# A change to a kernel

A Trainium2 kernel in Tile. Each change is traced through the code before it is run; then its result is given, and at the end why.

## The inputs

From the reference program:

~~~python
kernel_name = 'mk_adaln_d1_jaxref_r4_69b49a'
~~~

The reference program's inputs, by name, type and shape:

~~~text
L0_attn_out: float32 [4, 2048, 256]
L0_attn_Ww: float32 [256, 256]
L0_attn_Wr: float32 [256, 256]
L0_attn_decay: float32 [4]
L0_attn_log_alpha: float32 [4]
L0_ffn_w1_w: float32 [1024, 256]
L0_ffn_w1_s: float32 [1024]
L0_ffn_w2_w: float32 [1024, 256]
L0_ffn_w2_s: float32 [1024]
L0_ffn_h1_w: float32 [1024, 1024]
L0_ffn_h1_s: float32 [1024]
L0_ffn_h2_w: float32 [1024, 1024]
L0_ffn_h2_s: float32 [1024]
L0_ffn_w3_w: float32 [256, 1024]
L0_ffn_w3_s: float32 [256]
L0_c: float32 [4, 256]
L0_wmod: float32 [256, 1536]
~~~

## The kernel

This version passes the check below. Parts that the changes do not touch are left out, as marked.

~~~python
from contextlib import ExitStack, contextmanager
import numpy as np
import concourse.bass as bass
import concourse.tile as tile
from concourse import mybir
from concourse._compat import with_exitstack
F32 = mybir.dt.float32
FR = mybir.dt.float32r
BF = mybir.dt.bfloat16
U16 = mybir.dt.uint16
I32 = mybir.dt.int32
AF = mybir.ActivationFunctionType
ALU = mybir.AluOpType
AX = mybir.AxisListType
PSUM = bass.MemoryType.PSUM
DRAM = bass.MemoryType.DRAM
P = 128
C = 64
K = 32
IDENT = 0
KEPT = 128
DIFF, STRICT, PROW, TAIL = (KEPT + n for n in (0, 64, 128, 192))
NCONST = KEPT + 193
def constants():
    i = np.arange(P)
    t = (i % C)[:, None]
    col = np.arange(C)[None, :]
    out = np.zeros((P, NCONST), np.float32)
    out[:, IDENT:IDENT + P] = np.eye(P)
    out[:, DIFF:DIFF + C] = np.maximum(col - t, 0)
    out[:, STRICT:STRICT + C] = col > t
    out[:, PROW:PROW + C] = np.arange(C)
    out[:, TAIL] = C - 1 - i % C
    return out
def over(ap, dim, n):
    shape = list(ap.shape)
    shape.insert(dim, n)
    return ap.unsqueeze(dim).to_broadcast(shape)
class Engine:
    def __init__(self, eng):
        self.eng, self.last = eng, None
    def __getattr__(self, name):
        make = getattr(self.eng, name)
        def call(*args, **kwargs):
            made = make(*args, **kwargs)
            self.last = made.ins
            return made
        return call
@with_exitstack
def adaln_block_kernel(ctx: ExitStack, tc: tile.TileContext, x_in, ww, wr, decay, log_alpha, w1, w2, h1, h2, w3, scol,
                       s3, c_t, wmod, consts, out):
    nc = tc.nc
    B, T, D = x_in.shape
    H = decay.shape[0]
    HID = w1.shape[1]
    NK, NH = D // P, HID // P
    NS = T // C
    NP = NS // 2
    N = 2 * B * C
    EPS = 1e-5
    pe, dve, act, pool, sp = (Engine(e) for e in (nc.tensor, nc.vector, nc.scalar, nc.gpsimd, nc.sync))
    engines = (pe, dve, act, pool, sp)
    @contextmanager
    def stage():
        with ExitStack() as stack:
            for e in engines:
                if e.last is not None:
                    stack.enter_context(tc.issue_after(e.last))
            yield
    cp = ctx.enter_context(tc.tile_pool(name="const", bufs=1))
    ps2 = ctx.enter_context(tc.tile_pool(name="ps2", bufs=2, space=PSUM))
    ps1 = ctx.enter_context(tc.tile_pool(name="ps1", bufs=1, space=PSUM))
    pf = ctx.enter_context(tc.tile_pool(name="pf", bufs=3, space=PSUM))
    dp = ctx.enter_context(tc.tile_pool(name="dram", bufs=1, space=DRAM))
    kept = cp.tile([P, KEPT], F32, name="kept")
    ident = kept[:, IDENT:IDENT + P]
    wwT = cp.tile([P, NK, D], F32, name="wwT")
    wrT = cp.tile([P, 2, NK, D], F32, name="wrT")
    sc = cp.tile([P, 4, NH], F32, name="sc")
    LT = cp.tile([P, 4, C], F32, name="LT")
    NLT = cp.tile([P, 4, C], F32, name="NLT")
    gpT = cp.tile([P, 2, C], F32, name="gpT")
    gtail = cp.tile([P, H], F32, name="gtail")
    gC = cp.tile([P, 2], F32, name="gC")
    mod = cp.tile([P, 6, 2, D], F32, name="mod")
    half = cp.tile([P, 8], F32, name="half")
    SA, CA, GA, SB, CB, GB = range(6)
    fw1 = cp.tile([P, NK, HID], FR, name="fw1")
    fw2 = cp.tile([P, NK, HID], FR, name="fw2")
    fw3 = cp.tile([P, NH, D], FR, name="fw3")
    flag = cp.tile([1, 1], I32, name="flag")
    ys = [cp.tile([P, 2, D], F32, name=f"y{n}") for n in range(6)]
    rks = [cp.tile([P, 2, D], F32, name=f"rk{n}") for n in range(2)]
    keys = [cp.tile([P, 2, 2, 2, C + 1], F32, name=f"keys{n}") for n in range(2)]
    vs = [cp.tile([P, 2, D], F32, name=f"v{n}") for n in range(2)]
    rkgs = [cp.tile([P, 2, 2, 2, C], F32, name=f"rkg{n}") for n in range(2)]
    xn0 = rkgs[0].rearrange("q p n b t -> q (p n b t)").rearrange("q (n d) -> q n d", n=2)
    wkgs = [cp.tile([P, 2, D], F32, name=f"wkg{n}") for n in range(2)]
    hid = cp.tile([P, 2, D], F32, name="hid")
    IT = cp.tile([P, 2, 8, C], F32, name="IT")
    E = cp.tile([P, 2, 8, C], F32, name="E")
    S = cp.tile([P, 2, 4, C], F32, name="S")
    U = cp.tile([P, K, K], F32, name="U")
    Z = cp.tile([P, 16, K], F32, name="Z")
    Dm = cp.tile([P, 2, 8, K], F32, name="Dm")
    firsts = xn0, Dm.rearrange("q s u i -> q (s u i)").rearrange("q (n d) -> q n d", n=2)
    d1 = dp.tile([4, 2, 8, K, K], F32, name="d1")
    d2 = dp.tile([K, 4, 2, 8, K], F32, name="d2")
    fhs = [dp.tile([NH, P, NH, P], F32, name=f"fh{n}") for n in range(2)]
    dve.memset(half, -0.5)
    pool.memset(keys[0], 0.0)
    pool.memset(S, 0.0)
    pool.memset(wkgs[0], 0.0)
    ap = ctx.enter_context(tc.tile_pool(name="att", bufs=1))
    st = ctx.enter_context(tc.tile_pool(name="stats", bufs=2))
    def move(out, in_):
        sp.dma_start(out=out, in_=in_)
    def heads(t):
        return t.rearrange("q n (a d) -> q (n a) d", d=C)
    def load(s):
        for b in range(2):
            move(out=ys[s % 6][C * b:C * b + C], in_=x_in[b::2, s * C:(s + 1) * C, :].rearrange("q t d -> t q d"))
    def moments(s, tag="bs"):
        x = ys[s % 6]
        mv = st.tile([P, 2, 2], F32, tag="mv" + tag, name="mv", bufs=2)
        for n in range(2):
            bs = st.tile([P, 6], F32, tag="bs", name="bs")
            dve.bn_stats(bs, x[:, n, :])
            dve.bn_aggr(mv[:, n, :], bs)
        rs = st.tile([P, 2], F32, tag="rs" + tag, name="rs", bufs=2)
        dve.tensor_scalar(rs, mv[:, :, 1], EPS, None, ALU.add)
        pool.tensor_tensor(rs, rs, half[:, 0:2], ALU.pow)
        return mv, rs
    def modulated(to, s, got, shift, scale):
        x, (mv, rs) = ys[s % 6], got
        for n in range(2):
            dve.scalar_tensor_tensor(to[:, n, :], x[:, n, :], mv[:, n, 0:1], mod[:, scale, n, :], ALU.subtract, ALU.mult)
        for n in range(2):
            dve.scalar_tensor_tensor(to[:, n, :], to[:, n, :], rs[:, n:n + 1], mod[:, shift, n, :], ALU.mult, ALU.add)
    def local_hidden(s, hid, got):
        modulated(hid, s, got, SA, CA)
    def local_squares(hid):
        sq = ap.tile([P, 2, D], F32, tag="xn", name="sq")
        act.activation(sq, hid, AF.Square)
        return sq
    def local_sizes(sq):
        rn = st.tile([P, 8], F32, tag="rn", name="rn")
        dve.tensor_reduce(rn, heads(sq), AX.X, ALU.add)
        dve.tensor_scalar(rn, rn, 1e-24, None, ALU.max)
        pool.tensor_tensor(rn, rn, half, ALU.pow)
        return rn
    def local_units(s, hid, rn):
        pool.tensor_tensor(heads(rks[s % 2]), heads(hid), over(rn, 2, C), ALU.mult)
    def local_residual(s, hid):
        x = ys[s % 6]
        t = ap.tile([P, 2, D], F32, tag="tmp", name="gh")
        pool.tensor_tensor(t, hid, mod[:, GA], ALU.mult)
        pool.tensor_tensor(x, x, t, ALU.add)
    def local_keys(s, hid):
        key, rk = keys[s % 2], rks[s % 2]
        tp = ps2.tile([P, 2, 2, 2, P], F32, tag="a2", name="tp")
        for a, src in enumerate((hid, rk)):
            for p in range(2):
                for n in range(2):
                    pe.transpose(tp[:, a, p, n, :], src[:, n, p * P:(p + 1) * P], ident)
        k4, old = (t.rearrange("q p n b t -> q (p n b) t") for t in (key, keys[1 - s % 2]))
        if s > 0:
            act.copy(k4[:, :, 0:1], old[:, :, C:C + 1])
        act.copy(k4[:, :, 1:C + 1], tp[:, 1].rearrange("q p n (b t) -> q (p n b) t", t=C))
        hT = ap.tile([P, 2, 2, P], F32, tag="hT", name="hT")
        act.copy(hT[:, :, 0, :], tp[:, 0, :, 0, :])
        act.copy(hT[:, :, 1, :].rearrange("q p (b t) -> q p b t", t=C)[:, :, ::-1, :],
                 tp[:, 0, :, 1, :].rearrange("q p (b t) -> q p b t", t=C))
        return hT
    def local_reads(s):
        pool.tensor_tensor(rkgs[s % 2].rearrange("q p n b t -> q p (n b) t"),
                           keys[s % 2].rearrange("q p n b t -> q p (n b) t")[:, :, :, 1:C + 1], over(gpT, 2, 4), ALU.mult)
    def local_shift(s):
        rk, wkg = rks[s % 2], wkgs[s % 2]
        for b in range(2):
            if s > 0:
                move(out=wkg[C * b:C * b + 1], in_=rks[1 - s % 2][C * b + C - 1:C * b + C])
            move(out=wkg[C * b + 1:C * b + C], in_=rk[C * b:C * b + C - 1])
    def local_writes(s):
        w4 = wkgs[s % 2].rearrange("q n (a d) -> q n a d", d=C)
        pool.tensor_tensor(w4, w4, over(over(gtail, 1, 2), 3, C), ALU.mult)
    def local_values(s, hT):
        vp = ps1.tile([P, 2, D], F32, tag="a1", name="vp")
        for n in range(2):
            for k in range(NK):
                pe.matmul(vp[:, n, :], lhsT=hT[:, k, n, :], rhs=wwT[:, k, :], start=k == 0, stop=k == NK - 1)
        act.copy(vs[s % 2], vp)
    def local_grams(s, now=True):
        i, key = s % 2, keys[s % 2]
        G = ps2.tile([P, 2, 2, 256], F32, tag="a2", name="G")
# ... lines 196 to 203 left out
        def mask(m):
            to, at_, by = ((E, 0, NLT), (IT, 1, LT))[m]
            dve.tensor_tensor(to[:, i].rearrange("q (a n) t -> q a n t", n=2), g4[:, :, :, at_:at_ + C], over(by, 2, 2),
                              ALU.mult)
        if now:
            mask(0)
            mask(1)
        return mask
    def local_begin():
        for b in range(2):
            for k in range(2):
                r = slice(C * b + K * k, C * b + K * k + K)
                move(out=d1[2 * b + k].rearrange("s u j i -> j (s u) i"),
                     in_=E.rearrange("q s u i -> q (s u) i")[r, :, K * k:K * k + K])
        for g in range(2):
            move(out=U[C * g:C * g + C], in_=d1.rearrange("x s u j i -> (x s u) j i"))
        pool.memset(Z, 0.0)
        diag = Z.rearrange("q c i -> q (c i)")
        for g in range(2):
            pool.memset(diag[C * g:C * g + C, g::K + 2], 1.0)
    def local_inverse(j):
        n, w = j // 2 + 1, K - 1 - j
        t = ap.tile([P, 16, K], F32, tag="zt", name="zt")
        dve.tensor_tensor(t[:, 0:n, 0:w], Z[:, 0:n, j:j + 1].to_broadcast([P, n, w]), over(U[:, j, j + 1:K], 1, n),
                          ALU.mult)
        dve.tensor_tensor(Z[:, 0:n, j + 1:K], Z[:, 0:n, j + 1:K], t[:, 0:n, 0:w], ALU.add)
    def local_blocks():
        dst = d2.rearrange("(c g) x s u i -> g (x s u) c i", g=2)
        for g in range(2):
            move(out=dst[g], in_=Z[C * g:C * g + C])
        E4 = E.rearrange("q s (a n) i -> q (s a) n i", n=2)
        for b in range(2):
            for k in range(2):
                for n in range(2):
                    r = slice(C * (b ^ n) + K * k, C * (b ^ n) + K * k + K)
                    move(out=E4[r, :, n, K * k:K * k + K],
                         in_=d2[:, 2 * b + k].rearrange("j s (a n) i -> j (s a) n i", n=2)[:, :, n, :])
    def local_diagonal():
        E4, D4 = (t.rearrange("q s (a n) i -> q (s a) n i", n=2) for t in (E, Dm))
        dve.transpose(D4[:, :, 0, :], E4[:, :, 0, 0:K])
        for b in range(2):
            dve.transpose(D4[C * b:C * b + K, :, 1, :], E4[C * (1 - b):C * (1 - b) + K, :, 1, 0:K])
    def local_merge1():
        yp = ps2.tile([P, 2, 512], F32, tag="a2", name="yp")
        for i in range(2):
            for u in range(8):
                for b in range(2):
                    a, e, n, m = C * b, C * (b ^ u % 2), u % 2, (4 * i + u // 2) * K
                    pe.matmul(yp[e + K:e + C, n, m:m + K], lhsT=E[a:a + K, i, u, K:C], rhs=Dm[a:a + K, i, u, :],
                              start=True, stop=True)
        Y = ap.tile([P, 2, 8, K], F32, tag="zt", name="Y")
        for b in range(2):
            r = slice(C * b + K, C * b + C)
            act.copy(Y.rearrange("q s (a n) i -> q n (s a) i", n=2)[r],
                     yp[r, :, 0:8 * K].rearrange("q n (a i) -> q n a i", i=K))
        return Y
    def local_merge2(Y):
        ep = ps1.tile([P, 2, 8, K], F32, tag="a1", name="ep")
        for i in range(2):
            for u in range(8):
                for b in range(2):
                    a = C * b
                    pe.matmul(ep[a:a + K, i, u, :], lhsT=Y[a + K:a + C, i, u, :], rhs=E[a + K:a + C, i, u, K:C],
                              start=True, stop=True)
        for b in range(2):
            r = slice(C * b, C * b + K)
            act.copy(E[r, :, :, K:C], ep[r])
    UNITS = [(p, n, h, b) for p in range(2) for n in range(2) for h in range(2) for b in range(2)]
    BY_NH = [(p, n, h, b) for p in range(2) for b in range(2) for n in range(2) for h in range(2)]
    BY_NB = [(p, n, h, b) for p in range(2) for h in range(2) for n in range(2) for b in (1, 0)]
    def at(p, h):
        return slice(P * p + C * h, P * p + C * h + C)
    def rec_state(s):
        key, rkg, v = keys[s % 2], rkgs[s % 2], vs[s % 2]
        R = ps2.tile([P, 2, 512], F32, tag="a2", name="R")
        O = ps2.tile([P, 2, 512], F32, tag="a2", name="O")
        for p, n, h, b in UNITS:
            r, m = slice(C * h, C * h + C), (2 * n + p) * C
            e = C * (b ^ n)
            pe.matmul(R[e:e + C, h, m:m + C], lhsT=key[r, p, n, b, 0:C], rhs=S[r, b, 2 * p + n, :], start=True, stop=True)
        for p, n, h, b in BY_NH:
            r, o, m = slice(C * h, C * h + C), C * (h ^ n), (2 * p + b) * C
            pe.matmul(O[o:o + C, n, m:m + C], lhsT=S[r, b, 2 * p + n, :], rhs=rkg[r, p, n, b, :], start=True, stop=True)
        by = "q n (p h e) -> q h (n p) e"
        dve.tensor_tensor(v.rearrange(by, p=2, h=2), v.rearrange(by, p=2, h=2),
                          R[:, :, 0:256].rearrange("q h (m e) -> q h m e", e=C), ALU.subtract)
        oT = ap.tile([P, 4, 2, C], F32, tag="oT", name="oT", bufs=2)
        act.copy(oT.rearrange("q (p n) b t -> q n p (b t)", n=2), O[:, :, 0:256].rearrange("q n (p c) -> q n p c", p=2))
        return oT
    def rec_values(s):
        v = vs[s % 2]
        V = ps2.tile([P, 2, 512], F32, tag="a2", name="V")
        for p, n, h, b in BY_NB:
            q, e, u = slice(C * b, C * b + C), C * (b ^ n), 4 * h + 2 * p + n
            pe.matmul(V[q, n, at(p, h)], lhsT=E[e:e + C, s % 2, u, :], rhs=v[e:e + C, n, at(p, h)], start=True, stop=True)
        vn = ap.tile([P, 2, D], F32, tag="vn", name="vn")
        act.copy(vn, V[:, :, 0:D])
        return vn
    def rec_update(s, vn, oT):
        wkg = wkgs[s % 2]
        new = ps2.tile([P, 2, 2, 256], F32, tag="a2", name="new")
        OI, SS = new[:, :, 0, :], new[:, :, 1, :]
# ... lines 306 to 312 left out
        for p in range(2):
            m = slice(2 * p, 2 * p + 2)
            dve.scalar_tensor_tensor(S[:, :, m, :].rearrange("q b m e -> q b (m e)"),
                                     S[:, :, m, :].rearrange("q b m e -> q b (m e)"), gC[:, p:p + 1],
                                     SS[:, :, p * P:(p + 1) * P], ALU.mult, ALU.add)
        new4 = OI.rearrange("q b (m t) -> q m b t", t=C)
        if oT is None:
            oT = ap.tile([P, 4, 2, C], F32, tag="oT", name="oT", bufs=2)
# ... lines 321 to 324 left out
    def rec_out(s, oT):
        ap_ = ps1.tile([P, 2, D], F32, tag="a1", name="ap_")
        for n in range(2):
            for p in range(2):
                pe.matmul(ap_[:, n, :], lhsT=oT[:, 2 * p + n].rearrange("q b t -> q (b t)"), rhs=wrT[:, n, p, :],
                          start=p == 0, stop=p == 1)
        return ap_
    def rec_gain(s, ap_, eng=pool):
        y = ys[s % 6]
        t = ap.tile([P, 2, D], F32, tag="ga", name="ga")
        dve.tensor_tensor(t, ap_, mod[:, GA], ALU.mult)
        eng.tensor_tensor(y, y, t, ALU.add)
    def split(to, a, eng=None):
        act.copy(to[0], a)
        (eng or dve).tensor_tensor(to[1], a, to[0].bitcast(F32), ALU.subtract)
    def ffn_norm(s, got, xn=None):
        xn = ap.tile([P, 2, D], F32, tag="xn", name="xn") if xn is None else xn
        modulated(xn, s, got, SB, CB)
        return xn
    def ffn_turn(s, xn, hs, exact):
        tp = ps1.tile([P, NK, 2, P], F32, tag="a1", name="tpf")
        for k in range(NK):
            for n in range(2):
                pe.transpose(tp[:, k, n, :], xn[:, n, k * P:(k + 1) * P], ident)
        half_ = slice(s % 2 * B * C, (s % 2 + 1) * B * C)
        tp = tp.rearrange("q k n t -> q k (n t)")
        if exact:
            split([hs[:, :, 0, half_], hs[:, :, 1, half_]], tp)
        else:
            act.copy(hs[:, :, 0, half_], tp)
    class Ffn:
        GATED, GELU, LAST = 16, 64, 8
        UNITS = GATED + GELU + LAST
        def __init__(self, g, hs, fp, exact):
            self.g, self.a, self.fp, self.exact = g, hs, fp, exact
            self.parts = 2 if exact else 1
            self.next, self.new, self.coming, self.todo, self.lower, self.at = None, [], [], None, [], 0
        def run(self):
            for n, _ in enumerate(self.fractions()):
                while self.lower and self.lower[0][0] <= n:
                    self.lower.pop(0)[1]()
                self.at = n + 1
                yield
        def fractions(self):
            for o in range(NH):
                yield from self.gated(o)
            for layer in range(2):
                for o in range(NH):
                    yield from self.hidden(layer, o)
            yield from self.last()
        def cost(self, n):
            if n < self.GATED:
                got = (0.75, 0.7 if n == self.GATED - 1 else 0) if n % 2 else (0, 1.3)
            elif n < self.GATED + self.GELU:
                got = (0.75 if n % 4 == 1 else 0, 1.8 if n % 4 == 3 else 0)
            else:
                got = (0.75 if n == self.GATED + self.GELU + 1 or n >= self.UNITS - 3 and n % 2 else 0, 0)
            return 0.92, *got
        def boundary(self, n):
            left = -(n + 1 - self.GATED) % 32
            return 0.92 * left if n >= self.GATED - 4 and 0 < left < 4 else None
        def ring(self, k):
            return self.fp.tile([P, k, P], FR if self.exact else F32, tag="w", name="w", bufs=3)
        def fetch(self, src, o):
            t = self.ring(src.shape[0] // P)
            nc.sync.dma_start(out=t, in_=src[:, o:o + P].rearrange("(k p) o -> p k o", p=P))
            return t
        def acts(self, o):
            if o == 0:
                self.next = self.fp.tile([P, NH, self.parts, N], FR if self.exact else F32, tag="act", name="act")
            to = self.next[:, o, 0, :]
            if self.exact:
                to = self.fp.tile([P, N], F32, tag="raw", name="raw", bufs=4)
            return to
        def done(self, o, to, eng=dve, wait=0):
            if self.exact:
                high, low = (self.next[:, o, n, :] for n in range(2))
                act.copy(high, to)
                self.lower.append((self.at + wait, lambda: eng.tensor_tensor(low, to, high.bitcast(F32), ALU.subtract)))
            if o == NH - 1:
                self.a = self.next
        def product(self, ps, w, units):
            count = w.shape[1] * self.parts
            for m in range(count):
                k, i = divmod(m, self.parts)
                pe.matmul(ps, lhsT=w[:, k, :], rhs=self.a[:, k, i, :], start=m == 0, stop=m == count - 1)
                if (m + 1) * units % count == 0 and m < count - 1:
                    yield
        def gated(self, o):
            pair = []
            for w, src in ((fw1, w1), (fw2, w2)):
                ps = pf.tile([P, N], F32, tag="f", name="ps1")
                w = w[:, :, o * P:o * P + P] if self.exact else self.fetch(src, o * P)
                yield from self.product(ps, w, 1)
                pair.append(ps)
                if len(pair) == 1:
                    to = self.acts(o)
                    act.activation(to, ps, AF.Silu, scale=sc[:, 0, o:o + 1])
                    if self.todo:
                        self.done(*self.todo)
                    yield
            dve.scalar_tensor_tensor(to, pair[1], sc[:, 1, o:o + 1], to, ALU.mult, ALU.mult)
            self.todo = o, to, pool
            if o == NH - 1:
                self.done(o, to, wait=2)
# ... lines 430 to 432 left out
        def stream(self, m):
            if self.exact and m < 2 * NH:
                w = self.ring(NH)
                self.coming.append(w)
                act.dma_start(out=w.bitcast(F32), in_=fhs[m // NH][m % NH])
        def hidden(self, layer, o):
            ps = pf.tile([P, N], F32, tag="f", name="ps2")
            w = self.coming.pop(0) if self.exact else self.fetch((h1, h2)[layer], o * P)
            yield from self.product(ps, w, 4)
            to = self.acts(o)
            act.activation(to, ps, AF.Gelu, scale=sc[:, 2 + layer, o:o + 1])
            self.done(o, to, wait=2)
            self.stream(layer * NH + o + 3)
            yield
        def last(self):
            ps = [pf.tile([P, 2, D], F32, tag="f", name="ps3") for i in range(2)]
            most, count = (NH - 1) * self.parts, NH * self.parts
            def some(i, n, ms):
                at_ = slice((2 * i + n) * P, (2 * i + n + 1) * P)
                for d in (0,) if self.exact else range(0, D, P):
                    w = fw3 if self.exact else self.fetch(w3, d)
                    for m in ms if self.exact else range(count):
                        k, j = divmod(m, self.parts)
                        pe.matmul(ps[i][:, n, d:d + w.shape[2]], lhsT=self.a[:, k, j, at_], rhs=w[:, k, :],
                                  start=m == 0, stop=m == count - 1)
            for i in range(2):
                if self.exact:
                    some(i, 0, range(most))
                yield
                yield
            for i in range(2):
                some(i, 0, range(most, count))
                some(i, 1, range(count))
                t = ap.tile([P, 2, D], F32, tag="gb", name="gb")
                dve.tensor_tensor(t, ps[i], mod[:, GB], ALU.mult)
                self.new.append((2 * self.g + i, t))
                if self.g == NP - 1:
                    self.store(dve)
                yield
                yield
        def store(self, eng):
            s, t = self.new.pop(0)
            y = ys[s % 6]
            eng.tensor_tensor(y, y, t, ALU.add)
            for b in range(2):
                rows = out[b::2, s * C:(s + 1) * C, :].rearrange("q t d -> t q d")
                move(out=rows, in_=y[C * b:C * b + C])
    with tc.tile_pool(name="setup", bufs=1) as su:
        wmv = wmod.rearrange("(k p) o -> p k o", p=P)
        wm = [su.tile([P, NK, 2 * D], F32, name=f"wm{n}") for n in range(3)]
        act.dma_start(out=wm[0], in_=wmv[:, :, 0:2 * D])
        cT = su.tile([P, NK, B], F32, name="cT")
        move(out=cT, in_=c_t.rearrange("(k p) b -> p k b", p=P))
        dec = su.tile([P, 2, H], F32, name="dec")
        move(out=dec[:, 0, :], in_=decay.partition_broadcast(P))
        load(0)
        load(1)
        sk = su.tile([P, NCONST - KEPT], F32, name="sk")
        move(out=sk, in_=consts[:, KEPT:NCONST])
        move(out=kept, in_=consts[:, 0:KEPT])
        move(out=dec[:, 1, :], in_=log_alpha.partition_broadcast(P))
        load(2)
        move(out=wwT, in_=ww.rearrange("(k p) o -> p k o", p=P))
        parts = [(t, w, k) for t, w in ((fw1, w1), (fw2, w2)) for k in range(NK)]
        parts += [(fw3, w3, k) for k in range(0, NH, 4)] + [(fhs[n], w, k) for n, w in enumerate((h1, h2)) for k in range(NH)]
        staged, seen, known, gone = [], [], [], []
        def fetch(count):
            for n in range(count):
                t = su.tile([P, HID], F32, tag="st", name="st", bufs=14)
                _, w, k = parts[len(staged)]
                staged.append(t)
                k2 = HID // w.shape[1]
                act.dma_start(out=t.rearrange("q (k o) -> q k o", k=k2),
                              in_=w[P * k:P * (k + k2), :].rearrange("(k p) o -> p k o", p=P))
        bad = pf.tile([1, 512], F32, tag="f", name="bad")
        ones = su.tile([P, 1], BF, name="ones")
        dve.memset(ones, 1.0)
        def look(count):
            for n in range(len(seen), len(seen) + count):
                with stage():
                    low = su.tile([P, HID], BF, tag="low", name="low", bufs=3)
                    act.copy(low, staged[n].bitcast(U16).rearrange("q (o e) -> q o e", e=2)[:, :, 0])
                seen.append(low)
                if len(seen) - len(known) == 3:
                    counted()
        def counted():
            while len(known) < len(seen):
                n = len(known)
                known.append(n)
                with stage():
                    for m in range(2):
                        pe.matmul(bad, lhsT=ones, rhs=seen[n][:, 512 * m:512 * m + 512], start=n == 0 and m == 0,
                                  stop=n == len(parts) - 1 and m == 1)
        def keep(count):
            for n in range(count):
                at_ = 6 + len(gone)
                to, w, k = parts[at_]
                gone.append(at_)
                with stage():
                    act.dma_start(out=to[:, :, k, :].rearrange("o p c -> p o c"),
                                  in_=staged[at_].rearrange("q (o c) -> q o c", c=P))
        def part(at_, n):
            return sk[:, at_ - KEPT:at_ - KEPT + n]
        sg = su.tile([P, NK * B + H], F32, name="sg")
        gam = sg[:, NK * B:]
        act.activation(sg[:, 0:NK * B], cT.rearrange("q k b -> q (k b)"), AF.Sigmoid)
        act.activation(gam, dec[:, 0, :], AF.Sigmoid)
        scT = su.tile([P, NK, B], F32, name="scT")
        dve.tensor_tensor(scT.rearrange("q k b -> q (k b)"), cT.rearrange("q k b -> q (k b)"), sg[:, 0:NK * B], ALU.mult)
        scb = su.tile([P, NK, B, C], F32, name="scb")
        dve.tensor_copy(scb, over(scT, 3, C))
        with stage():
            fetch(12)
        lg = su.tile([P, H], F32, name="lg")
        with stage():
            act.activation(lg, gam, AF.Ln)
        def rows(n, k):
            return scb[:, k, 2 * n:2 * n + 2, :].rearrange("q b t -> q (b t)")
        def modulation(j):
            got = []
            for n in range(2):
                ps = pf.tile([P, 2, D], F32, tag="f", name="ps_mod")
                for k in range(NK):
                    pe.matmul(ps, lhsT=rows(n, k), rhs=wm[j][:, k, :], start=k == 0, stop=k == NK - 1)
                got.append(ps)
            return got
        with stage():
            got = [moments(0), moments(1)]
            for n, ps in enumerate(modulation(0)):
                dve.tensor_copy(mod[:, SA, n, :], ps[:, 0, :])
                dve.tensor_scalar(mod[:, CA, n, :], ps[:, 1, :], 1.0, None, ALU.add)
            lgc = su.tile([P, 2], F32, name="lgc")
            for h in range(2):
                r = slice(C * h, C * h + C)
                act.copy(lgc[r, :], lg[r, :].rearrange("q (p h) -> q h p", h=2)[:, h, :])
            for p in range(2):
                for h in range(2):
                    head = 2 * p + h
                    act.activation(LT[:, 2 * h + p, :], part(DIFF, C), AF.Exp, scale=lg[:, head:head + 1])
            act.activation(gtail, lg, AF.Exp, scale=part(TAIL, 1))
            for p in range(2):
                act.activation(gpT[:, p, :], part(PROW, C), AF.Exp, scale=lgc[:, p:p + 1])
            act.activation(gC, lgc, AF.Exp, scale=float(C))
        hids = [su.tile([P, 2, D], F32, name=f"hid{n}") for n in range(3)] + [hid]
        def begin(s, got):
            local_hidden(s, hids[s], got)
            sq = ap.tile([P, 2, D], F32, tag="xn", name="sq")
            dve.tensor_tensor(sq, hids[s], hids[s], ALU.mult)
            return local_sizes(sq)
        with stage():
            rn = begin(0, got[0])
            local_units(0, hids[0], rn)
        with stage():
            rn = begin(1, got[1])
            local_units(1, hids[1], rn)
            dve.tensor_tensor(LT, LT, over(part(STRICT, C), 1, 4), ALU.mult)
            dve.tensor_scalar(NLT, LT, -1.0, None, ALU.mult)
        look(2)
        with stage():
            hT0 = local_keys(0, hids[0])
        with stage():
            local_values(0, hT0)
        with stage():
            hT1 = local_keys(1, hids[1])
            masks = [local_grams(0, False), local_grams(1, False)]
        with stage():
            masks[0](0)
            masks[1](0)
        with stage():
            local_begin()
            local_shift(0)
            local_shift(1)
            masks[0](1)
            masks[1](1)
            got = moments(2)
        with stage():
            local_values(1, hT1)
        look(10)
        counted()
        with stage():
            rn = begin(2, got)
        with stage():
            for n in range(6):
                to, w, k = parts[n]
                k2 = HID // w.shape[1]
                dve.tensor_copy(to[:, k:k + k2, :].rearrange("q k o -> q (k o)"), staged[n])
            local_units(2, hids[2], rn)
        with stage():
            first = su.tile([K, K], F32, name="first")
            act.copy(first, U[P - K:P, 0, :])
            fetch(4)
            move(out=wm[1], in_=wmv[:, :, 2 * D:4 * D])
            move(out=wm[2], in_=wmv[:, :, 4 * D:6 * D])
            load(3)
            move(out=wrT[:, 0], in_=wr.rearrange("(k p) o -> p k o", p=P))
            for h in range(2):
                move(out=wrT[C * (1 - h):C * (1 - h) + C, 1], in_=wr.rearrange("(k h p) o -> h p k o", h=2, p=C)[h])
            s3b = su.tile([P, D], F32, name="s3b")
            move(out=s3b, in_=s3.partition_broadcast(P))
            move(out=sc, in_=scol)
        for j in range(K - 1):
            with stage():
                local_inverse(j)
        alc = su.tile([P, 2, 2], F32, name="alc")
        with stage():
            for h in range(2):
                r = slice(C * h, C * h + C)
                for n in range(2):
                    act.copy(alc[r, n, :], dec[r, 1, :].rearrange("q (p h) -> q h p", h=2)[:, h ^ n, :])
            act.activation(alc, alc, AF.Exp)
        with stage():
            for n, ps in enumerate(modulation(1)):
                act.copy(mod[:, GA, n, :], ps[:, 0, :])
                act.copy(mod[:, SB, n, :], ps[:, 1, :])
        keep(6)
        with stage():
            hT = local_keys(2, hids[2])
        with stage():
            for n, ps in enumerate(modulation(2)):
                act.activation(mod[:, CB, n, :], ps[:, 0, :], AF.Identity, bias=1.0)
                act.copy(mod[:, GB, n, :], ps[:, 1, :])
        look(4)
        counted()
        def bounded(to):
            ab = su.tile([P, D], F32, tag="size", name="size", bufs=2)
            dve.scalar_tensor_tensor(ab, to, -1.0, to, ALU.mult, ALU.max)
            dve.tensor_scalar(ab, ab, 0.25, None, ALU.max)
            dve.tensor_scalar(to, to, 0.0, 2.0, ALU.is_ge, ALU.mult)
            dve.scalar_tensor_tensor(to, to, -1.0, ab, ALU.add, ALU.mult)
        with stage():
            local_blocks()
            pool.tensor_copy(first[:, 0:1], Z[0:K, K // 2 - 1, K - 1:K])
        with stage():
            for n in range(2):
                bounded(mod[:, GA, n, :])
            local_writes(0)
            local_writes(1)
            local_reads(1)
        with stage():
            for n in range(2):
                bounded(mod[:, GB, n, :])
            dve.tensor_tensor(mod[:, GB], mod[:, GB], over(s3b, 1, 2), ALU.mult)
            local_residual(0, hids[0])
        with stage():
            got = moments(3)
            for p in range(2):
                for n in range(2):
                    dve.tensor_scalar(wrT[:, n, p, :], wrT[:, n, p, :], alc[:, n, p:p + 1], None, ALU.mult)
        with stage():
            local_diagonal()
            act.copy(first[:, 0:1], Dm[0:K, 1, 7, K - 1:K])
            fetch(6)
        keep(2)
        with stage():
            Y = local_merge1()
            local_residual(1, hids[1])
        with stage():
            local_merge2(Y)
        with stage():
            vn = rec_values(0)
            rn = begin(3, got)
        with stage():
            oT = rec_update(0, vn, None)
            local_shift(2)
            local_units(3, hid, rn)
            local_residual(2, hids[2])
        look(2)
        with stage():
            oT1 = rec_state(1)
        with stage():
            vn = rec_values(1)
        with stage():
            a = rec_out(0, oT)
        look(1)
        with stage():
            rec_gain(0, a, dve)
        with stage():
            oT = rec_update(1, vn, oT1)
        with stage():
            got = moments(0)
            a = rec_out(1, oT)
            local_shift(3)
        look(1)
        with stage():
            local_values(2, hT)
        with stage():
            hT = local_keys(3, hid)
        with stage():
            masks = [local_grams(2, False), local_grams(3, False)]
            ffn_norm(0, got, firsts[0])
        with stage():
            rec_gain(1, a, dve)
        look(2)
        counted()
        some = su.tile([1, 1], F32, name="some")
        with stage():
            got = moments(1)
        with stage():
            for m in range(2):
                masks[0](m)
        with stage():
            ffn_norm(1, got, firsts[1])
        with stage():
            dve.tensor_reduce(some, bad, AX.X, ALU.add)
            dve.tensor_scalar(flag, some, 0.0, None, ALU.is_gt)
        with stage():
            for m in range(2):
                masks[1](m)
            local_begin()
            local_values(3, hT)
            for k in range(NH):
                move(out=fhs[1][:, :, k, :], in_=h2[k * P:(k + 1) * P, :].rearrange("p (o c) -> o p c", c=P))
    val = nc.values_load(flag, min_val=0, max_val=1)
    COSTS = {"state": (1.05, 0.75, 0.6, (("a2", 2.6), ("a2", 2.6))), "merge1": (0.5, 0, 1.2, (("a2", 2.4),)),
             "merge2": (0.6, 0, 1.2, (("a1", 2.4),)), "V": (0.5, 0, 0.6, (("a2", 1.8),)),
             "update": (1.05, 1.7, 0, (("a2", 3.2),)), "out": (1.55, 0, 0, (("a1", 9.0),)), "gain": (0, 0.75, 0, ()),
             "fmom": (0, 1.3, 0, ()), "norm": (0, 2.0, 0, ()), "turn": (0.45, 0.75, 0.6, (("a1", 2.6),)),
             "mom": (0, 1.3, 0, ()), "hidden": (0, 2.0, 0, ()), "squares": (0, 0, 0.65, ()), "sizes": (0, 0.9, 0, ()),
             "keys": (0.85, 0, 1.7, (("a2", 2.9),)), "values": (1.55, 0, 0.6, (("a1", 2.5),)),
             "gram": (0.6, 1.4, 0, (("a2", 2.7),)), "row": (0, 0.55, 0, ()), "diag": (0, 1.3, 0, ())}
    class Beside:
        RANK = ("diag", "merge1", "merge2", "V", "update", "state1", "gram", "begin", "blocks", "keys", "gain", "out", "fmom",
                "norm", "turn", "units1", "row", "state0", "units0", "sizes", "squares", "shift", "reads", "values",
                "writes", "residual", "hidden", "mom", "load")
        SHARED = {"squares": "sizes", "norm": "turn"}
        APART = ("row", "mom", "hidden", "sizes")
        def __init__(self, exact, fp, done):
            self.exact, self.fp, self.hs, self.had = exact, fp, None, {}
            self.t, self.dve, self.act, self.limit, self.gated, self.taken, self.ahead = 0.0, 0.0, 0.0, None, False, False, False
            self.free = {"a1": [0.0], "a2": [0.0, 0.0]}
            self.done = dict.fromkeys(done, -20.0) | {("begin", 1): -2.0}
            self.todo = []
            for g in range(NP):
                self.pair(g)
            self.todo.sort(key=lambda e: self.RANK.index(f"{e[0][0]}{e[0][1] % 2}" if e[0][0] in ("state", "units") else e[0][0]))
        def add(self, kind, s, what, args, after, to=None):
            if (kind, s) not in self.done:
                self.todo.append(((kind, s), what, args, after, to))
        def step(self, s):
            oT = f"oT{s % 2}"
            self.add("state", s, rec_state, (s,), [("update", s - 1, 2.8), ("out", s - 2, 0), ("reads", s, 2.5)], oT)
            self.add("V", s, rec_values, (s,), [("merge2", s // 2, 4.2), ("state", s, 3.6), ("values", s, 3.5)], "vn")
            self.add("update", s, rec_update, (s, "vn", oT), [("V", s, 2.2), ("writes", s, 2.0)], oT)
            self.add("out", s, rec_out, (s, oT), [("update", s, 4.0), ("gain", s - 1, 0)], "ap")
            self.add("gain", s, rec_gain, (s, "ap"), [("out", s, 1.9), ("residual", s, 3.5)])
            self.add("fmom", s, lambda s: moments(s, "f"), (s,), [("gain", s, 3.0), ("norm", s - 2, 0)], f"fmv{s % 2}")
            self.add("norm", s, ffn_norm, (s, f"fmv{s % 2}"), [("fmom", s, 2.8), ("turn", s - 1, 0)], "xn")
            self.add("turn", s, self.turn, (s, "xn"), [("norm", s, 2.6)] + ([("gated", s // 2 - 1, 0)] if s > 1 else []))
        def local(self, s):
            g = s // 2
            self.add("load", s, load, (s,), [("store", s - 6, 0)] if s > 5 else [])
            self.add("mom", s, moments, (s,), [("load", s, 6.0), ("hidden", s - 1, 0)], "mv")
            self.add("hidden", s, local_hidden, (s, hid, "mv"),
                     [("mom", s, 2.8), ("keys", s - 1, 0), ("residual", s - 1, 1.5)])
            self.add("squares", s, local_squares, (hid,), [("hidden", s, 2.4), ("sizes", s - 1, 0)], "sq")
            self.add("sizes", s, local_sizes, ("sq",), [("squares", s, 1.2)], "rn")
            self.add("units", s, local_units, (s, hid, "rn"), [("sizes", s, 1.5), ("shift", s - 1, 0), ("keys", s - 2, 0)])
            self.add("residual", s, local_residual, (s, hid), [("units", s, 0)])
            self.add("keys", s, local_keys, (s, hid), [("units", s, 4.0), ("values", s - 1, 0), ("gram", s - 2, 0),
                                                       ("state", s - 2, 0), ("reads", s - 2, 0)], "hT")
            self.add("reads", s, local_reads, (s,), [("keys", s, 2.0), ("state", s - 2, 0)])
            self.add("values", s, local_values, (s, "hT"), [("keys", s, 2.4), ("V", s - 2, 0)])
            self.add("shift", s, local_shift, (s,), [("units", s, 3.0), ("update", s - 2, 0)])
            self.add("writes", s, local_writes, (s,), [("shift", s, 4.5)])
            self.add("gram", s, local_grams, (s,), [("keys", s, 2.8), ("V", g * 2 - 1, 0), ("update", g * 2 - 1, 0)])
        def pair(self, g):
            a, b = 2 * g, 2 * g + 1
            if g > 0:
                self.add("diag", g, local_diagonal, (), [("blocks", g, 10.0)])
                self.add("merge1", g, local_merge1, (), [("diag", g, 2.2)], "Y")
                self.add("merge2", g, local_merge2, ("Y",), [("merge1", g, 3.2)])
            self.step(a)
            self.step(b)
# ... lines 806 to 812 left out
        def turn(self, s, xn):
            if s % 2 == 0:
                self.hs = self.fp.tile([P, NK, 2 if self.exact else 1, N], FR if self.exact else F32, tag="hs",
                                       name="hs", bufs=1)
            ffn_turn(s, xn, self.hs, self.exact)
        def ready(self, key, after):
# ... lines 819 to 835 left out
        def hinders(self, n, soon):
            key = self.todo[n][0]
            kept = self.t, self.dve, self.act, {k: list(v) for k, v in self.free.items()}
            self.takes(key)
            self.t = kept[0]
            late = any(m < n and kept[0] < r < kept[0] + 4 and self.todo[m][0][0] not in self.APART
                       and (self.ready(self.todo[m][0], self.todo[m][3]) or 0) > r + 0.1 for r, m in soon)
            self.t, self.dve, self.act, self.free = kept
            return late
        def takes(self, key):
            on_pe, on_dve, on_act, tiles = COSTS.get(key[0], (0, 0, 0, ()))
            start = self.t
            self.passed(on_pe, on_dve, on_act)
            for k, time in tiles:
                self.free[k].sort()
                self.free[k][0] = max(start + time, self.dve + 0.3 if on_dve else 0, self.act + 0.3 if on_act else 0)
            if key[0] == "gain":
                self.free["a1"] = [self.dve + 0.3]
        def issue(self, e):
            key, what, args, _, to = e
            self.todo.remove(e)
            with stage():
                got = what(*(self.had[a] if isinstance(a, str) else a for a in args))
            if to:
                self.had[to] = got
            if key[0] in self.SHARED:
                self.taken = True
# ... lines 863 to 866 left out
        def run(self, until=None):
            while True:
                soon = [(r, n) for n, e in enumerate(self.todo) if (r := self.ready(e[0], e[3])) is not None]
                now = next((n for r, n in soon if r <= self.t and not self.hinders(n, soon)), None)
                if now is not None:
                    self.issue(self.todo[now])
                elif until and until not in self.done:
                    self.t = max(self.t + 0.2, min(soon)[0])
                else:
                    return
        def passed(self, on_pe, on_dve, on_act):
            self.t += on_pe
            if on_dve:
                self.dve = max(self.dve, self.t) + on_dve
            if on_act:
                self.act = max(self.act, self.t) + on_act
    SET_UP = [(kind, s) for s in range(4) for kind in (
# ... lines 884 to 888 left out
    def steps(exact):
        for e in engines:
            e.last = None
        with tc.tile_pool(name="ffn", bufs=2) as fp:
            beside = Beside(exact, fp, SET_UP)
            for s in range(2):
                with stage():
                    beside.turn(s, firsts[s])
            f = None
            for g in range(NP):
# ... lines 899 to 902 left out
                while True:
# ... lines 904 to 910 left out
                    if before and n == Ffn.GATED + 1:
                        with stage():
                            before.store(pool)
                        beside.done["store", 2 * g - 1] = beside.t
                    if g < NP - 1 and n == Ffn.UNITS - 3:
                        with stage():
                            f.store(pool)
                        beside.done["store", 2 * g] = beside.t
                    if n == Ffn.GATED - 1:
# ... lines 920 to 927 left out
def kernel(**inputs):
# ... lines 929 to 941 left out
    for name, a in given.items():
        a = np.ascontiguousarray(a)
        arrays[f"in_{name}_dram"] = a
        args.append(nc.dram_tensor(f"in_{name}_dram", a.shape, mybir.dt.from_np(a.dtype), kind="ExternalInput").ap())
    shape = g["L0_attn_out"].shape
    args.append(nc.dram_tensor("out_0_dram", shape, F32, kind="ExternalOutput").ap())
# ... lines 948 to 952 left out
~~~

## The check

Each version is built for the chip and then run in the instruction-level simulator with its race detector on. The run must end, and the outputs must be finite and agree with the reference within bounds. A version can fail by a data race, a semaphore race, a deadlock, NaN or inf, wrong values, a read of memory that it has not written, or a refusal by the build. The simulator fills memory that was never written with NaN and refuses most reads of bytes that still belong to an earlier tile. Tile gives a tile its slot at its first write; tiles of one tag take their slots in the order in which the code first writes them, while other ready work may be reordered; a deadlock over slots is found when the kernel is built. The race detector takes semaphore waits and drains, with what follows from them, as order. Queue order serves between TensorE's matmuls and transposes, except in the row-tile case below; on another engine it does not order a compute instruction's write after an earlier compute instruction's read, whatever the distance. It also counts as data races, when nothing orders them, two engines on one PSUM bank and 32-partition quadrant, reads included; two matmuls from different row tiles of one tiling mode into one bank and quadrant; and two Pool instructions in which different Q7 cores both read or both write the same 16 partitions, the cores being counted from each operand's start partition. A wait on an engine's compute instruction covers its earlier compute instructions. Most reads of SBUF or PSUM bytes last written under another tensor's name are refused, padding included.

## Change 1, to the kernel above

~~~diff
--- before.py
+++ after.py
@@ -498,7 +498,7 @@
         staged, seen, known, gone = [], [], [], []
         def fetch(count):
             for n in range(count):
-                t = su.tile([P, HID], F32, tag="st", name="st", bufs=14)
+                t = su.tile([P, HID], F32, tag="st", name="st", bufs=12)
                 _, w, k = parts[len(staged)]
                 staged.append(t)
                 k2 = HID // w.shape[1]
@@ -506,15 +506,12 @@
                               in_=w[P * k:P * (k + k2), :].rearrange("(k p) o -> p k o", p=P))
         bad = pf.tile([1, 512], F32, tag="f", name="bad")
         ones = su.tile([P, 1], BF, name="ones")
-        dve.memset(ones, 1.0)
         def look(count):
             for n in range(len(seen), len(seen) + count):
                 with stage():
-                    low = su.tile([P, HID], BF, tag="low", name="low", bufs=3)
+                    low = su.tile([P, HID], BF, tag="low", name="low", bufs=9)
                     act.copy(low, staged[n].bitcast(U16).rearrange("q (o e) -> q o e", e=2)[:, :, 0])
                 seen.append(low)
-                if len(seen) - len(known) == 3:
-                    counted()
         def counted():
             while len(known) < len(seen):
                 n = len(known)
@@ -542,7 +539,7 @@
         scb = su.tile([P, NK, B, C], F32, name="scb")
         dve.tensor_copy(scb, over(scT, 3, C))
         with stage():
-            fetch(12)
+            fetch(8)
         lg = su.tile([P, H], F32, name="lg")
         with stage():
             act.activation(lg, gam, AF.Ln)
@@ -587,7 +584,6 @@
             local_units(1, hids[1], rn)
             dve.tensor_tensor(LT, LT, over(part(STRICT, C), 1, 4), ALU.mult)
             dve.tensor_scalar(NLT, LT, -1.0, None, ALU.mult)
-        look(2)
         with stage():
             hT0 = local_keys(0, hids[0])
         with stage():
@@ -607,8 +603,7 @@
             got = moments(2)
         with stage():
             local_values(1, hT1)
-        look(10)
-        counted()
+        look(6)
         with stage():
             rn = begin(2, got)
         with stage():
@@ -644,15 +639,14 @@
             for n, ps in enumerate(modulation(1)):
                 act.copy(mod[:, GA, n, :], ps[:, 0, :])
                 act.copy(mod[:, SB, n, :], ps[:, 1, :])
-        keep(6)
+        keep(4)
         with stage():
             hT = local_keys(2, hids[2])
         with stage():
             for n, ps in enumerate(modulation(2)):
                 act.activation(mod[:, CB, n, :], ps[:, 0, :], AF.Identity, bias=1.0)
                 act.copy(mod[:, GB, n, :], ps[:, 1, :])
-        look(4)
-        counted()
+        look(3)
         def bounded(to):
             ab = su.tile([P, D], F32, tag="size", name="size", bufs=2)
             dve.scalar_tensor_tensor(ab, to, -1.0, to, ALU.mult, ALU.max)
@@ -662,6 +656,8 @@
         with stage():
             local_blocks()
             pool.tensor_copy(first[:, 0:1], Z[0:K, K // 2 - 1, K - 1:K])
+            pool.memset(ones, 1.0)
+        counted()
         with stage():
             for n in range(2):
                 bounded(mod[:, GA, n, :])
@@ -669,9 +665,14 @@
             local_writes(1)
             local_reads(1)
         with stage():
-            for n in range(2):
-                bounded(mod[:, GB, n, :])
-            dve.tensor_tensor(mod[:, GB], mod[:, GB], over(s3b, 1, 2), ALU.mult)
+            local_diagonal()
+            act.copy(first[:, 0:1], Dm[0:K, 1, 7, K - 1:K])
+            fetch(4)
+        keep(2)
+        with stage():
+            fetch(2)
+        with stage():
+            Y = local_merge1()
             local_residual(0, hids[0])
         with stage():
             got = moments(3)
@@ -679,15 +680,8 @@
                 for n in range(2):
                     dve.tensor_scalar(wrT[:, n, p, :], wrT[:, n, p, :], alc[:, n, p:p + 1], None, ALU.mult)
         with stage():
-            local_diagonal()
-            act.copy(first[:, 0:1], Dm[0:K, 1, 7, K - 1:K])
-            fetch(6)
-        keep(2)
-        with stage():
-            Y = local_merge1()
+            local_merge2(Y)
             local_residual(1, hids[1])
-        with stage():
-            local_merge2(Y)
         with stage():
             vn = rec_values(0)
             rn = begin(3, got)
@@ -696,14 +690,21 @@
             local_shift(2)
             local_units(3, hid, rn)
             local_residual(2, hids[2])
+        look(1)
+        keep(2)
+        with stage():
+            fetch(4)
+        with stage():
+            oT1 = rec_state(1)
+        with stage():
+            vn = rec_values(1)
         look(2)
         with stage():
-            oT1 = rec_state(1)
-        with stage():
-            vn = rec_values(1)
+            for n in range(2):
+                bounded(mod[:, GB, n, :])
+            dve.tensor_tensor(mod[:, GB], mod[:, GB], over(s3b, 1, 2), ALU.mult)
         with stage():
             a = rec_out(0, oT)
-        look(1)
         with stage():
             rec_gain(0, a, dve)
         with stage():
@@ -712,7 +713,7 @@
             got = moments(0)
             a = rec_out(1, oT)
             local_shift(3)
-        look(1)
+        look(2)
         with stage():
             local_values(2, hT)
         with stage():
@@ -722,16 +723,20 @@
             ffn_norm(0, got, firsts[0])
         with stage():
             rec_gain(1, a, dve)
+        look(4)
+        counted()
+        some = su.tile([1, 1], F32, name="some")
+        with stage():
+            got = moments(1)
         look(2)
         counted()
-        some = su.tile([1, 1], F32, name="some")
-        with stage():
-            got = moments(1)
+        with stage():
+            ffn_norm(1, got, firsts[1])
+        look(22 - len(seen))
+        counted()
         with stage():
             for m in range(2):
                 masks[0](m)
-        with stage():
-            ffn_norm(1, got, firsts[1])
         with stage():
             dve.tensor_reduce(some, bad, AX.X, ALU.add)
             dve.tensor_scalar(flag, some, 0.0, None, ALU.is_gt)
~~~

### Trace

1. The hunks in order:
 - `st` ring 14 → 12 slots of [P, HID] F32.
 - `dve.memset(ones, 1.0)` removed; `low` ring 3 → 9; automatic `counted()` at three removed from `look`.
 - `fetch(12)` → `fetch(8)`.
 - `look(2)` removed; `look(10)`, `counted()` → `look(6)`.
 - `keep(6)` → `keep(4)`; `look(4)`, `counted()` → `look(3)`.
 - `pool.memset(ones, 1.0)` and `counted()` placed after `local_blocks`.
 - GB bounding moved out; `local_diagonal`, `fetch(4)`, `keep(2)`, `fetch(2)`, `local_merge1` moved up; residual 0 and 1 each one stage later.
 - `look(1)`, `keep(2)`, `fetch(4)` before `rec_state(1)`; `look(2)` and GB bounding after `rec_values(1)`; `look(1)` → `look(2)` after `rec_out(1)`.
 - Late looks of 4, 2 and `22 - len(seen)`, each followed by `counted()`; `masks[0]` moved after `ffn_norm(1, ...)`.

2. Sizes. Four heads of C=64 give D=256 and NK=2. `GATED = 16` is two per o, so NH=8 and HID=1024. `x_in[b::2]` fills two rows, so B=4. `parts` holds 2+2 for fw1/fw2, 2 for fw3 (k=0,4), 16 for fhs: 22. Fetches: 8+4+4+2+4 = 22, counting the unchanged `fetch(4)` beside `wm[1]`. Keeps: 4+2+2 = 8, parts 6..13, all of `fhs[0]`; `fhs[1]` still comes from `h2` by the final moves. Looks: 6+3+1+2+2+4+2 = 20, then 22-20 = 2. `stop=n == len(parts) - 1` is reached at n=21.

3. Staging ring of 12. Does any fetch reuse a slot whose readers come later in the code?
 - Tiles 0..7 and 8..11 fill slots 0..11 with no reuse.
 - Tiles 12..15 take slots 0..3. Readers of 0..3 are `look(6)` and the six `dve.tensor_copy(to[...], staged[n])`, both earlier.
 - Tiles 16, 17 take slots 4, 5, with the same readers.
 - Tiles 18..21 take slots 6..9. Readers are `keep(4)` (6..9), `look(3)` (6,7,8) and `look(1)` (9). That `look(1)` stands directly before `keep(2)` and `fetch(4)`, so tile 9 is the tight one and is covered.
 No fetch on the Activation queue waits for a later Activation instruction.

4. Is each staged tile fetched before it is read? `look(6)` reads 0..5 of 8 fetched. `keep(4)` reads 6..9 and `look(3)` reads 6..8 of 12 fetched. The first `keep(2)` reads 10, 11. The second reads 12, 13, with 18 fetched by then. The looks then reach 10..11, 12..13, 14..17 (highest fetched 21), 18..19 and 20..21. All are written first, under the same tile.

5. `low` ring of 9, with fewer evacuations. First counted covers 0..8, exactly nine tiles with no reuse. Tiles 9, 10, 11, 12, 13, 14..17 are again nine, each reusing a slot read by the first counted, which precedes them in code. The counted after `look(4)` frees 9..17; tiles 18, 19 reuse slots of 9, 10, and 20, 21 those of 11, 12. Had the look before it been one longer, tile 18 would have waited on a counted written afterwards. The count is exactly nine, so there is no slot cycle.

6. `ones`. The only readers are the matmuls in `counted()`, and the first call now follows `pool.memset(ones, 1.0)`. The target is SBUF BF16, legal for Pool. Its stage neighbour `pool.tensor_copy(first[:, 0:1], Z[0:K, ...])` starts at partition 0, as do the memset and the following `local_writes` and `local_reads`, so core assignments agree. Pool waits for Z, which DVE finished by then; nothing in Z's chain waits on the first counted.

7. `bad` in `pf` tag `f`, three slots, gets its slot at first write. Formerly that came between modulation 0 and 1; now it comes after all six modulation tiles. These take slots a, b, c, a, b, c, and `bad` takes a, after modulation 1's second tile is released by its `act.copy` reads, which are earlier. It then owns its bank until `tensor_reduce`. `start` at n=0, m=0 clears the bank; the Trainium skill's PSUM page says later matmuls without the flag add where the bit is set. No other tile lives in that bank, so interleaved groups elsewhere cannot clear it. `some` is reduced after the last counted.

8. SBUF space. `low` grows 6 × 2048 = 12288 B and `st` shrinks 2 × 4096 = 8192 B: +4096 B. Setup pool now:
 - wm 12288, st 49152, low 18432, scb 2048, hids 6144, s3b 1024, size 2048, sk 800, first 128: 92064.
 - cT, dec, ones, scT, lg, lgc, alc, some at 32 each, sg 64: 320. Total 92384.
 The `ffn` pool, opened after setup closes over the same remaining pools, in the exact arm: act 2 × 32768, hs 8192, w 3 × 4096, raw 4 × 2048 = 94208. Const, att and stats add about 118464 to either, so setup reaches 210848 of about 208 KiB. The setup pool remains below the ffn pool, which fits beside the same neighbours in the unchanged program.

9. Moved DVE and PE work. `local_diagonal` reads E after `local_blocks` and writes Dm; merge1 reads both, merge2 reads Y, `rec_values(0)` follows. Tag `zt` keeps its order: the inverse temporaries, then Y. Residuals 0 and 1 read `mod[:, GA]` after its bounding, and precede `rec_gain(0)` and `rec_gain(1)`. `moments(3)` still precedes `begin(3, got)`. `wrT` is scaled before `rec_out(0)`.

10. GB bounding. `mod[:, GB]` is filled at modulation(2) and used only in `last` of the FFN; `s3b` is loaded earlier. Tag `size` has two slots, and the GA uses are finished with earlier in code. Late placement changes no value.

11. `masks[0]` later. G tiles of grams 2 and 3 hold both `a2` slots until the masks. Between them the code has `ffn_norm(0)`, `rec_gain(1)`, looks, counted, `moments(1)` and `ffn_norm(1)`: none takes `a2`. Does `ffn_norm(1, got, firsts[1])` write Dm too early? Dm's last reader there is merge1, earlier, and the mask writes only E and IT. `local_begin` still follows both masks. Lines of `local_grams` are left out; its printed mask lines suffice here.

12. `a1` has one slot: `vp` of `local_values(2)` waits for `ap_` of `rec_out(1)`, read by `rec_gain(1)` later in code. Does the new order tie DVE to a later PE instruction? DVE before that gain has `ffn_norm(0)`, fed by `moments(0)`; GB bounding is far earlier and needs no PE. `look(2)` there is Activation copies into slots freed by the first counted, ahead on PE. `look(4)` and its counted come after the gain. The printed lines add no edge from the gain back to `vp`.

13. Weighing. Tile derives the waits for every moved access, and totals, slots and the accumulation flags agree. The riskiest new access is tile 18's fetch into slot 6 through tile 21 into slot 9, closed by `look(1)` before it; second is `low` filling exactly nine, closed by `counted()` after `look(4)`. Remaining doubt lies in left-out lines and the 2 KiB of space. The forecast is a pass.

Verdict before the run: it passes the check (chance of passing: 88 in 100).

### Result

The version passed the check.

## Why change 1 passed

A near version deadlocked:

~~~text
DeadlockException: Deadlock detected!
Tile st_758 (needed by I-759, InstDMACopy from kernel.py::45) is waiting for a slot of tag 'st' (without tag= or offset=, a tile's tag is its name) of pool 'setup' (bufs=12); all of that tag's slots are held by st_371, st_373, st_375, st_377, st_575, st_577, st_579, st_581, st_585, st_587, st_754, st_756.
If the tiles on a line above must be live at the same time, raise bufs= for their tag or give some of them another tag.
  line 951, in kernel: with tile.TileContext(nc, schedule_with_timeline_sim=True) as tc:
~~~

From that version to this one:

~~~diff
--- before.py
+++ after.py
@@ -510,5 +510,5 @@
             for n in range(len(seen), len(seen) + count):
                 with stage():
-                    low = su.tile([P, HID], BF, tag="low", name="low", bufs=8)
+                    low = su.tile([P, HID], BF, tag="low", name="low", bufs=9)
                     act.copy(low, staged[n].bitcast(U16).rearrange("q (o e) -> q o e", e=2)[:, :, 0])
                 seen.append(low)
@@ -647,5 +647,5 @@
                 act.activation(mod[:, CB, n, :], ps[:, 0, :], AF.Identity, bias=1.0)
                 act.copy(mod[:, GB, n, :], ps[:, 1, :])
-        look(2)
+        look(3)
         def bounded(to):
             ab = su.tile([P, D], F32, tag="size", name="size", bufs=2)
@@ -691,4 +691,6 @@
             local_units(3, hid, rn)
             local_residual(2, hids[2])
+        look(1)
+        keep(2)
         with stage():
             fetch(4)
~~~

The easiest place to break was the last `fetch(4)`, which brings `staged` tiles 18..21 into a `st` ring of 12. They take the places of tiles 6, 7, 8 and 9, so every reader of those four must be written earlier. `keep(4)` reads 6..9, `look(3)` reads 6..8, and `look(1)` just before `keep(2)` and `fetch(4)` reads 9.

The near version had `look(2)` and no `look(1)`, so tiles 8 and 9 were looked at only after that fetch. Its message fits: `st_371` to `st_377` are likely tiles 8..11, `st_754` and `st_756` tiles 18 and 19, and `st_758` tile 20, which needs tile 8's slot. The fetch and the later `act.copy` are both Activation work, and `stage()` puts each stage behind the last, so the copy could not come first.

The extra look comes with `bufs=9`: `look(6)` and `look(3)` write nine `low` tiles before the first `counted()`, and 1+2+2+4 write nine more before the next. The added `keep(2)` reads tiles 12 and 13, which frees nothing for this fetch.

The rule is in the code and the message: a slot is free only when its tile's readers are done, and where all of the tag's slots are held, at least one must have no reader ordered behind the tile that waits.

On a chip. No chip run of this version is shown, and a pass in the simulator leaves that open.

The trace in hindsight. The forecast was right. Step 3 decided it: it mapped tiles 18..21 to slots 6..9 and named `look(1)` as the line that covers tile 9; the near version lacks that line and also looks at tile 8 too late. Step 5 closed the partner risk, nine `low` tiles before each of the first two `counted()` calls. One detail of step 1 is false: `local_residual(1, hids[1])` moves one stage later, but `local_residual(0, hids[0])`, once in the stage right after `local_writes`, now has four stages between (the diagonal, two of `keep(2)` and `fetch(2)`). The forecast does not rest on it. The recount agrees: 22 fetched, 8 kept, 20 looked at before the last `22 - len(seen)`, and 210848 bytes of about 208 KiB. The pass settles the doubt over the remaining space of about 2,000 bytes and over the moved `masks[0]`. Step 11 leaned on the printed part of `local_grams`, and step 12 argued from the printed lines only.

To carry over. When a staging ring shrinks and its readers move, list for each reused slot every reader of the old tile and check that all are written before the fetch that reuses it; then recount the ring those readers write into.
